# First version of a whole-sequence recurrent sandwich kernel: layernorm, diagonal tanh recurrence and fp8-weight gated FFN, pipelined over 128-step blocks on five engines with hand-written semaphores

A Trainium2 kernel in raw Bass, reviewed for correctness before it was run.

## The reference

~~~python
import numpy as np
import jax
import jax.numpy as jnp
def _softmax(x, axis=-1):
    return jax.nn.softmax(x, axis=axis)
def _gelu(x):
    return jax.nn.gelu(x, approximate=True)
def _silu(x):
    return jax.nn.silu(x)
def _sigmoid(x):
    return jax.nn.sigmoid(x)
def _layernorm(x, axis=-1, eps=1e-05):
    m = jnp.mean(x, axis=axis, keepdims=True)
    v = jnp.var(x, axis=axis, keepdims=True)
    return (x - m) / jnp.sqrt(v + eps)
def _scatter_add(tgt, idx, src, axis=0):
    return tgt.at[idx].add(src)
def _segment_sum(src, seg, n):
    return jax.ops.segment_sum(src, seg, n)
kernel_name = 'mk_sandwich_d1_jaxref_r4_2120cc'
def setup_inputs(seed: int=0):
    np.random.seed(seed)
    _w = jnp.asarray
    def _L0_attn_setup():
        import jax, jax.numpy as jnp
        import numpy as np
        DIM = 512
        HIDDEN = 1024
        BATCH = 4
        SEQ = 512
        key = jax.random.key(seed)
        ks = jax.random.split(key, 4)
        scale_in = 1.0 / np.sqrt(DIM)
        scale_out = 1.0 / np.sqrt(HIDDEN)
        return {'x': jax.random.normal(ks[0], (BATCH, SEQ, DIM), dtype=jnp.float32), 'W_in': jax.random.normal(ks[1], (HIDDEN, DIM), dtype=jnp.float32) * scale_in, 'b_in': jnp.zeros((HIDDEN,), dtype=jnp.float32), 'W_out': jax.random.normal(ks[2], (DIM, HIDDEN), dtype=jnp.float32) * scale_out, 'b_out': jnp.zeros((DIM,), dtype=jnp.float32), 'gamma': jnp.ones((HIDDEN,), dtype=jnp.float32), 'beta': jnp.zeros((HIDDEN,), dtype=jnp.float32)}
    _L0_attn_in = _L0_attn_setup()
    def _L0_ffn_setup():
        import jax, jax.numpy as jnp
        import numpy as np
        B, S, H, I = (1, 64, 512, 1536)
        def _quantized_matmul(x, w, scale):
            wq = w.astype(jnp.float8_e4m3fn).astype(x.dtype)
            y = jnp.einsum('bsi,io->bso', x, wq)
            return y * scale
        key = jax.random.key(seed)
        ks = jax.random.split(key, 7)
        return {'x': jax.random.normal(ks[0], (B, S, H), dtype=jnp.float32), 'gate_w': jax.random.normal(ks[1], (H, I), dtype=jnp.float32) * 0.02, 'up_w': jax.random.normal(ks[2], (H, I), dtype=jnp.float32) * 0.02, 'down_w': jax.random.normal(ks[3], (I, H), dtype=jnp.float32) * 0.02, 'gate_scale': jax.random.uniform(ks[4], (I,), dtype=jnp.float32, minval=0.5, maxval=1.5), 'up_scale': jax.random.uniform(ks[5], (I,), dtype=jnp.float32, minval=0.5, maxval=1.5), 'down_scale': jax.random.uniform(ks[6], (H,), dtype=jnp.float32, minval=0.5, maxval=1.5)}
    _L0_ffn_in = _L0_ffn_setup()
    _d = {'L0_attn_x': _L0_attn_in['x'], 'L0_attn_W_in': _L0_attn_in['W_in'], 'L0_attn_b_in': _L0_attn_in['b_in'], 'L0_attn_W_out': _L0_attn_in['W_out'], 'L0_attn_b_out': _L0_attn_in['b_out'], 'L0_attn_gamma': _L0_attn_in['gamma'], 'L0_attn_beta': _L0_attn_in['beta'], 'L0_ffn_gate_w': _L0_ffn_in['gate_w'], 'L0_ffn_up_w': _L0_ffn_in['up_w'], 'L0_ffn_down_w': _L0_ffn_in['down_w'], 'L0_ffn_gate_scale': _L0_ffn_in['gate_scale'], 'L0_ffn_up_scale': _L0_ffn_in['up_scale'], 'L0_ffn_down_scale': _L0_ffn_in['down_scale']}
    _x0 = _d['L0_attn_x']
    _d['L0_attn_x'] = jax.random.normal(jax.random.fold_in(jax.random.key(seed), 1), (2, 1024, 512), dtype=_x0.dtype)
    del _x0
    return _d
def reference(L0_attn_x, L0_attn_W_in, L0_attn_b_in, L0_attn_W_out, L0_attn_b_out, L0_attn_gamma, L0_attn_beta, L0_ffn_gate_w, L0_ffn_up_w, L0_ffn_down_w, L0_ffn_gate_scale, L0_ffn_up_scale, L0_ffn_down_scale):
    def _L0_attn_ref(x, W_in, b_in, W_out, b_out, gamma, beta):
        import jax, jax.numpy as jnp
        import numpy as np
        DIM = 512
        HIDDEN = 1024
        BATCH = 4
        SEQ = 512
        u = jnp.einsum('bsd,hd->bsh', x, W_in) + b_in
        def step(state, u_t):
            s = jnp.tanh(u_t + state * gamma + beta)
            return (s, s)
        init = jnp.zeros((x.shape[0], W_in.shape[0]), dtype=x.dtype)
        _, states = jax.lax.scan(step, init, jnp.swapaxes(u, 0, 1))
        states = jnp.swapaxes(states, 0, 1)
        y = jnp.einsum('bsh,dh->bsd', states, W_out) + b_out
        return y
    def _L0_ffn_ref(x, gate_w, up_w, down_w, gate_scale, up_scale, down_scale):
        import jax, jax.numpy as jnp
        import numpy as np
        B, S, H, I = (1, 64, 512, 1536)
        def _quantized_matmul(x, w, scale):
            wq = w.astype(jnp.float8_e4m3fn).astype(x.dtype)
            y = jnp.einsum('bsi,io->bso', x, wq)
            return y * scale
        gate = jax.nn.silu(_quantized_matmul(x, gate_w, gate_scale))
        up = _quantized_matmul(x, up_w, up_scale)
        fuse = gate * up
        return _quantized_matmul(fuse, down_w, down_scale)
    x = L0_attn_x
    x = x + _layernorm(_L0_attn_ref(_layernorm(x, axis=-1), L0_attn_W_in, L0_attn_b_in, L0_attn_W_out, L0_attn_b_out, L0_attn_gamma, L0_attn_beta), axis=-1)
    x = x + _layernorm(_L0_ffn_ref(_layernorm(x, axis=-1), L0_ffn_gate_w, L0_ffn_up_w, L0_ffn_down_w, L0_ffn_gate_scale, L0_ffn_up_scale, L0_ffn_down_scale), axis=-1)
    return x
_drawn_inputs = setup_inputs
def setup_inputs(seed=0):
    import zlib
    import numpy as np
    out = dict(_drawn_inputs(seed))
    spreads = {'L0_attn_b_in': (0.0, 0.1),
     'L0_attn_b_out': (0.0, 0.1),
     'L0_attn_gamma': (1.0, 0.2),
     'L0_attn_beta': (0.0, 0.1)}
    factors = {}
    for name, (base, spread) in spreads.items():
        noise = np.random.default_rng([zlib.crc32(name.encode()), seed]).standard_normal(out[name].shape)
        drawn = base * np.exp(spread * noise) if base else spread * noise
        out[name] = jnp.asarray(drawn.astype(out[name].dtype))
    for name, factor in factors.items():
        out[name] = (out[name] * factor).astype(out[name].dtype)
    return out
~~~

## The kernel

A first version; none has passed the check yet.

The kernel runs the full block in chunks of 128 time steps. While one block goes through the serial tanh recurrence, the next block is normalised and projected, the previous one goes through the output projection and FFN, and the one before that is finished and stored. Each step of the recurrence is one VectorE scan over (state, u) pairs and one ScalarE tanh. The FFN weights are rounded to e4m3 on chip by adding and removing a binade-scaled constant, and activations are split into high and low float32r parts. Engines synchronise through token semaphores that the consumer waits on and decrements.

~~~python
from contextlib import ExitStack
import concourse.bass as bass
from concourse import mybir
P = 128
F32 = mybir.dt.float32
F32R = mybir.dt.float32r
I32 = mybir.dt.int32
ALU = mybir.AluOpType
ACT = mybir.ActivationFunctionType
AX_X = mybir.AxisListType.X
LN_EPS = 1e-5
EXPONENT_BITS = 0x7F800000
LEAST_NORMAL = 2.0 ** -6
ROUNDING_CONSTANT = 1.5 * 2.0 ** 20
E4M3FN_OVERFLOW = 464.0
HUGE = 1e38
class Queue:
    def __init__(self):
        self.items = {"sync": [], "tensor": [], "vector": [], "scalar": [], "gpsimd": []}
        self.added = 0
    def add(self, engine, slot, emit, rank=1):
        self.added += 1
        self.items[engine].append((slot, rank, self.added, emit))
    def emit(self, engine, eng, n):
        for _, _, _, emit in sorted(self.items[engine], key=lambda item: item[:3]):
            emit(eng, n)
def take(eng, sem, count=1):
    eng.wait_ge(sem, count)
    eng.sem_inc(sem, -count)
def pass_on(eng, sem):
    eng.sem_inc(sem, 1)
def recurrent_sandwich_kernel(nc, x, w_in_t, w_out_t, b_in, beta, gamma, b_out, gate_w, up_w, down_w,
                              gate_scale, up_scale, down_scale, identity, out):
    batch, seq, dim = x.shape
    hidden = w_in_t.shape[1]
    inner = gate_w.shape[1]
    KD = dim // P
    KH = hidden // P
    KI = inner // P
    T = 128
    NB = seq // T
    CH = KH * batch
    TOK = batch * T
    SLICES = 4
    TS = T // SLICES
    HALF = dim // 2
    assert T == P and TOK == 256 and dim == 512 and seq % T == 0
    x_blocks = x.rearrange("b (n t) d -> n t b d", t=T)
    out_blocks = out.rearrange("b (n t) d -> n t b d", t=T)
    with ExitStack() as ctx:
        def sb(name, shape, dt=F32):
            return ctx.enter_context(nc.sbuf_tensor(name, shape, dt))
        def ps(name, shape):
            return ctx.enter_context(nc.psum_tensor(name, shape, F32))
        def sem(name):
            return ctx.enter_context(nc.semaphore(name))
        w_in_sb = sb("w_in_sb", [P, KD, hidden])
        w_out_sb = sb("w_out_sb", [P, KH, dim])
        gate_q = sb("gate_q", [P, KD, inner], F32R)
        up_q = sb("up_q", [P, KD, inner], F32R)
        down_q = sb("down_q", [P, KI, dim], F32R)
        ident = sb("ident", [P, P])
        b_out_rows = sb("b_out_rows", [P, dim])
        down_scale_rows = sb("down_scale_rows", [P, dim])
        cols = sb("cols", [P, 3, KH])
        u_bias = sb("u_bias", [P, KH])
        gate_scale_raw = sb("gate_scale_raw", [P, KI])
        gate_scale_sb = sb("gate_scale_sb", [P, KI])
        up_scale_sb = sb("up_scale_sb", [P, KI])
        minus_half = sb("minus_half", [P, 2])
        warm = sb("warm", [P, 2])
        factors = sb("factors", [P, CH, 2])
        RAW = 3
        raw = sb("raw", [P, RAW, dim])
        rounder = sb("rounder", [P, RAW, dim])
        pieces = []
        for k in range(KD):
            for w_dram, w_q in ((gate_w, gate_q), (up_w, up_q)):
                for c in range(inner // dim):
                    pieces.append((w_dram[k * P:(k + 1) * P, c * dim:(c + 1) * dim],
                                   w_q[:, k, c * dim:(c + 1) * dim]))
        for i in range(KI):
            pieces.append((down_w[i * P:(i + 1) * P, :], down_q[:, i, :]))
        NP = len(pieces)
        peaks = sb("peaks", [P, NP])
        guard = sb("guard", [P, 4])
        x_in = sb("x_in", [P, batch, dim])
        x_norm_t = sb("x_norm_t", [P, KD, TOK])
        u_rows = sb("u_rows", [P, CH, T])
        pairs = sb("pairs", [P, T, CH, 2])
        states = sb("states", [P, CH, T])
        x_res = sb("x_res", [P, batch, dim])
        y = sb("y", [P, batch, dim])
        x1 = sb("x1", [P, batch, dim])
        x1_norm = sb("x1_norm", [P, batch, dim])
        x1_hi = sb("x1_hi", [P, KD, TOK], F32R)
        x1_lo = sb("x1_lo", [P, KD, TOK], F32R)
        NF = 3
        sigm = sb("sigm", [P, NF, TOK])
        gated = sb("gated", [P, NF, TOK])
        fused = sb("fused", [P, NF, TOK])
        fused_hi = sb("fused_hi", [P, NF, TOK], F32R)
        fused_lo = sb("fused_lo", [P, NF, TOK], F32R)
        z = sb("z", [P, batch, dim])
        stats = {w: sb(f"stats_{w}", [P, batch, 2, nc.vector.BN_STATS_DIM]) for w in "xyrz"}
        mean_var = {w: sb(f"mean_var_{w}", [P, batch, nc.vector.BN_AGGR_DIM]) for w in "xyrz"}
        var_eps = {w: sb(f"var_eps_{w}", [P, batch]) for w in "xyrz"}
        rstd = {w: sb(f"rstd_{w}", [P, batch]) for w in "xyrz"}
        preact = ps("preact", [P, 2, CH, 2])
        wide = [ps(f"wide{i}", [P, 512]) for i in range(4)]
        NG = 3
        gate_up = [ps(f"gate_up{i}", [P, 2, TOK]) for i in range(NG)]
        s_const_in = sem("s_const_in")
        s_small_in = sem("s_small_in")
        s_w_in_in = sem("s_w_in_in")
        s_w_out_in = sem("s_w_out_in")
        s_ident_in = sem("s_ident_in")
        s_raw_in = [sem(f"s_raw_in{i}") for i in range(RAW)]
        s_raw_free = [sem(f"s_raw_free{i}") for i in range(RAW)]
        s_piece_ready = sem("s_piece_ready")
        s_pool_pieces = sem("s_pool_pieces")
        s_pool_self = sem("s_pool_self")
        s_self = {w: sem(f"s_self_{w}") for w in ("x", "y", "r", "z", "fused", "pieces", "setup")}
        s_warm = sem("s_warm")
        s_setup = sem("s_setup")
        s_scale_ready = sem("s_scale_ready")
        s_quantised = sem("s_quantised")
        s_guarded = sem("s_guarded")
        s_x_in = sem("s_x_in")
        s_x_in_free = sem("s_x_in_free")
        s_mv = {w: sem(f"s_mv_{w}") for w in "xyrz"}
        s_rstd = {w: sem(f"s_rstd_{w}") for w in "xyrz"}
        s_x_norm = sem("s_x_norm")
        s_t1 = sem("s_t1")
        s_x_norm_t = sem("s_x_norm_t")
        s_x_norm_t_free = sem("s_x_norm_t_free")
        s_u_psum = sem("s_u_psum")
        s_u_rows = sem("s_u_rows")
        s_u_rows_free = sem("s_u_rows_free")
        s_pairs_u = sem("s_pairs_u")
        s_preact = sem("s_preact")
        s_state = sem("s_state")
        s_slice_done = sem("s_slice_done")
        s_slice_copied = sem("s_slice_copied")
        s_states = sem("s_states")
        s_states_free = sem("s_states_free")
        s_wide_free = [sem(f"s_wide_free{i}") for i in range(4)]
        s_gate_up_free = [sem(f"s_gate_up_free{i}") for i in range(NG)]
        s_y_psum = sem("s_y_psum")
        s_x_res = sem("s_x_res")
        s_x_res_free = sem("s_x_res_free")
        s_y_norm = sem("s_y_norm")
        s_x1 = sem("s_x1")
        s_x1_norm = sem("s_x1_norm")
        s_x1_norm_free = sem("s_x1_norm_free")
        s_t2 = sem("s_t2")
        s_x1_hi = sem("s_x1_hi")
        s_x1_split = sem("s_x1_split")
        s_x1_split_free = sem("s_x1_split_free")
        s_gate_up = sem("s_gate_up")
        s_sigm = sem("s_sigm")
        s_fused = sem("s_fused")
        s_fused_free = sem("s_fused_free")
        s_fused_split = sem("s_fused_split")
        s_fused_split_free = sem("s_fused_split_free")
        s_z_psum = sem("s_z_psum")
        s_z_norm = sem("s_z_norm")
        s_out_ready = sem("s_out_ready")
        s_out_stored = sem("s_out_stored")
        def ln_stats(q, slot, w, src, b):
            for half in range(2):
                def halves(eng, n, half=half):
                    eng.bn_stats(stats[w][:, b, half, :], src[:, b, half * HALF:(half + 1) * HALF]).then_inc(
                        s_self[w], 1)
                q.add("vector", slot + half, halves)
            def aggregate(eng, n):
                take(eng, s_self[w], 2)
                eng.bn_aggr(mean_var[w][:, b, :], stats[w][:, b, :, :].rearrange("p h s -> p (h s)")).then_inc(
                    s_mv[w], 1)
            q.add("vector", slot + 2, aggregate)
            def root(eng, n):
                take(eng, s_mv[w])
                eng.tensor_scalar(var_eps[w][:, b:b + 1], mean_var[w][:, b, 1:2], LN_EPS, 1.0, ALU.add,
                                  ALU.mult).then_inc(s_pool_self, 1)
                take(eng, s_pool_self)
                eng.tensor_tensor(rstd[w][:, b:b + 1], var_eps[w][:, b:b + 1], minus_half[:, 0:1],
                                  ALU.pow).then_inc(s_rstd[w], 1)
            q.add("gpsimd", slot + 2, root)
        def ln_apply(eng, w, dst, src, b):
            take(eng, s_rstd[w])
            return eng.tensor_scalar(dst[:, b, :], src[:, b, :], mean_var[w][:, b, 0:1], rstd[w][:, b:b + 1],
                                     ALU.subtract, ALU.mult)
        def setup(q):
            def loads(eng, n):
                eng.dma_start(x_in[:, :, :], x_blocks[0]).then_inc(s_x_in, 16)
                eng.dma_start(ident[:, :], identity).then_inc(s_ident_in, 16)
                eng.dma_start(cols[:, 0, :], b_in).then_inc(s_small_in, 16)
                eng.dma_start(cols[:, 1, :], beta).then_inc(s_small_in, 16)
                eng.dma_start(cols[:, 2, :], gamma).then_inc(s_small_in, 16)
                eng.dma_start(gate_scale_raw[:, :], gate_scale).then_inc(s_const_in, 16)
                eng.dma_start(up_scale_sb[:, :], up_scale).then_inc(s_const_in, 16)
                eng.dma_start(w_in_sb[:, :, :], w_in_t.rearrange("(k p) h -> p k h", p=P)).then_inc(s_w_in_in, 16)
            q.add("sync", 0, loads)
            def late_loads(eng, n):
                eng.dma_start(b_out_rows[:, :], b_out.to_broadcast([P, dim])).then_inc(s_const_in, 16)
                eng.dma_start(down_scale_rows[:, :], down_scale.to_broadcast([P, dim])).then_inc(s_const_in, 16)
                eng.dma_start(w_out_sb[:, :, :], w_out_t.rearrange("(k p) d -> p k d", p=P)).then_inc(s_w_out_in, 16)
            q.add("sync", 1, late_loads)
            def first_vector(eng, n):
                eng.memset(warm[:, :], 0.0).then_inc(s_warm, 1)
                eng.memset(factors[:, :, :], 0.0).then_inc(s_self["setup"], 1)
                eng.memset(pairs[:, 0, :, :], 0.0).then_inc(s_self["setup"], 1)
                take(eng, s_self["setup"], 2)
                pass_on(eng, s_setup)
            q.add("vector", 0, first_vector)
            def first_pool(eng, n):
                eng.memset(minus_half[:, :], -0.5).then_inc(s_pool_self, 1)
                take(eng, s_pool_self)
                take(eng, s_setup)
            q.add("gpsimd", 0, first_pool)
            def small_vector(eng, n):
                take(eng, s_small_in, 48)
                eng.tensor_tensor(u_bias[:, :], cols[:, 0, :], cols[:, 1, :], ALU.add).then_inc(s_self["setup"], 1)
                for b in range(batch):
                    eng.tensor_copy(factors[:, b:CH:batch, 1], cols[:, 2, :]).then_inc(s_self["setup"], 1)
                take(eng, s_self["setup"], 1 + batch)
                pass_on(eng, s_scale_ready)
            q.add("vector", 3, small_vector)
            def warm_up(eng, n):
                take(eng, s_warm)
                eng.activation(warm[:, 0:1], warm[:, 1:2], ACT.Sigmoid)
                take(eng, s_scale_ready)
            q.add("scalar", 0, warm_up)
        def by_pool(i):
            return i % 3 != 2
        LAST_POOL_PIECE = max(i for i in range(NP) if by_pool(i))
        def convert(q, i, slot):
            src, dst = pieces[i]
            r = i % RAW
            on_pool = by_pool(i)
            def load(eng, n):
                take(eng, s_raw_free[r])
                eng.dma_start(raw[:, r, :], src).then_inc(s_raw_in[r], 16)
            q.add("sync", slot, load)
            def binade(eng, n):
                take(eng, s_raw_in[r], 16)
                eng.tensor_scalar(rounder[:, r, :].bitcast(I32), raw[:, r, :].bitcast(I32), EXPONENT_BITS, None,
                                  ALU.bitwise_and).then_inc(s_self["pieces"], 1)
            q.add("vector", slot, binade)
            def peak(eng, n):
                eng.tensor_reduce(peaks[:, i:i + 1], raw[:, r, :], AX_X, ALU.max,
                                  apply_absolute_value=True).then_inc(s_self["pieces"], 1)
            q.add("vector", slot + 1, peak)
            def constant(eng, n):
                take(eng, s_self["pieces"], 2)
                eng.tensor_scalar(rounder[:, r, :], rounder[:, r, :], LEAST_NORMAL, ROUNDING_CONSTANT, ALU.max,
                                  ALU.mult).then_inc(s_piece_ready if on_pool else s_self["pieces"], 1)
            q.add("vector", slot + 2, constant)
            def add_constant(eng, n):
                me = s_pool_self if on_pool else s_self["pieces"]
                take(eng, s_piece_ready if on_pool else s_self["pieces"])
                eng.tensor_tensor(raw[:, r, :], raw[:, r, :], rounder[:, r, :], ALU.add).then_inc(me, 1)
            def take_off(eng, n):
                me = s_pool_self if on_pool else s_self["pieces"]
                take(eng, me)
                ins = eng.tensor_tensor(dst, raw[:, r, :], rounder[:, r, :], ALU.subtract)
                if i < NP - RAW:
                    ins.then_inc(s_raw_free[r], 1)
                else:
                    ins.then_inc(me, 1)
                    take(eng, me)
                    if i == LAST_POOL_PIECE:
                        pass_on(eng, s_pool_pieces)
            who = "gpsimd" if on_pool else "vector"
            q.add(who, slot + 3, add_constant)
            q.add(who, slot + (3 if on_pool else 4), take_off)
        def finish_weights(q, slot):
            def steps(eng, n):
                def step(ins):
                    ins.then_inc(s_self["pieces"], 1)
                    take(eng, s_self["pieces"])
                step(eng.tensor_reduce(guard[:, 0:1], peaks[:, :], AX_X, ALU.max))
                step(eng.tensor_scalar(guard[:, 1:2], guard[:, 0:1], E4M3FN_OVERFLOW, E4M3FN_OVERFLOW, ALU.max,
                                       ALU.subtract))
                step(eng.tensor_scalar(guard[:, 2:3], guard[:, 1:2], HUGE, HUGE, ALU.mult, ALU.mult))
                step(eng.tensor_scalar(guard[:, 3:4], guard[:, 2:3], 0.0, None, ALU.mult))
                step(eng.tensor_scalar(gate_scale_sb[:, :], gate_scale_raw[:, :], guard[:, 3:4], None, ALU.add))
                pass_on(eng, s_guarded)
                take(eng, s_pool_pieces)
                pass_on(eng, s_quantised)
            q.add("vector", slot, steps)
        def before(q, at, load_next, first=False):
            for b in range(batch):
                if b == 0:
                    def arrived(eng, n):
                        take(eng, s_x_in, 16)
                    q.add("vector", at["ln1"], arrived)
                ln_stats(q, at["ln1"] + 3 * b, "x", x_in, b)
            for b in range(batch):
                def norm(eng, n, b=b):
                    ln_apply(eng, "x", x_in, x_in, b).then_inc(s_x_norm, 1)
                q.add("vector", at["ln1"] + 10 + 2 * b, norm)
            if load_next is not None:
                def load(eng, n):
                    take(eng, s_x_in_free)
                    if isinstance(n, int):
                        src = x_blocks[load_next(n)]
                    else:
                        src = x_blocks[bass.ds(load_next(n), 1)].rearrange("o t b d -> (o t) b d")
                    eng.dma_start(x_in[:, :, :], src).then_inc(s_x_in, 16)
                q.add("sync", at["t1"] + 5, load)
            for b in range(batch):
                bank = 2 + b
                def transposes(eng, n, b=b, bank=bank):
                    if first and b == 0:
                        take(eng, s_ident_in, 16)
                    take(eng, s_x_norm)
                    take(eng, s_wide_free[bank])
                    for k in range(KD):
                        ins = eng.transpose(wide[bank][:, k * P:(k + 1) * P], x_in[:, b, k * P:(k + 1) * P],
                                            ident[:, :])
                    ins.then_inc(s_t1, 1)
                q.add("tensor", at["t1"] + b, transposes)
                for half in range(2):
                    def copy(eng, n, b=b, bank=bank, half=half):
                        if half == 0:
                            take(eng, s_t1)
                            if b == 0:
                                take(eng, s_x_norm_t_free)
                            if b == batch - 1:
                                pass_on(eng, s_x_in_free)
                        ks = slice(half * KD // 2, (half + 1) * KD // 2)
                        ins = eng.copy(x_norm_t[:, ks, b * P:(b + 1) * P],
                                       wide[bank][:, half * HALF:(half + 1) * HALF].rearrange(
                                           "p (k t) -> p k t", t=P))
                        if half == 1:
                            ins.then_inc(s_x_norm_t, 1)
                    q.add("scalar", at["t1"] + 3 + 2 * b + half, copy)
            for m in range(KH // 2):
                bank = m % 2
                def project(eng, n, m=m, bank=bank):
                    if m == 0:
                        if first:
                            take(eng, s_w_in_in, 16)
                        take(eng, s_x_norm_t, batch)
                        for b in range(batch):
                            pass_on(eng, s_wide_free[2 + b])
                    take(eng, s_wide_free[bank])
                    for jj in range(2):
                        j = 2 * m + jj
                        for k in range(KD):
                            ins = eng.matmul(wide[bank][:, jj * TOK:(jj + 1) * TOK],
                                             w_in_sb[:, k, j * P:(j + 1) * P], x_norm_t[:, k, :],
                                             start=(k == 0), stop=(k == KD - 1))
                    ins.then_inc(s_u_psum, 1)
                q.add("tensor", at["u"] + 7 * m, project)
                for jj in range(2):
                    def add_bias(eng, n, m=m, bank=bank, jj=jj):
                        j = 2 * m + jj
                        if jj == 0:
                            take(eng, s_u_psum)
                            if m == 0:
                                take(eng, s_u_rows_free)
                            if m == KH // 2 - 1:
                                pass_on(eng, s_x_norm_t_free)
                        ins = eng.activation(u_rows[:, j * batch:(j + 1) * batch, :].rearrange("p b t -> p (b t)"),
                                             wide[bank][:, jj * TOK:(jj + 1) * TOK], ACT.Identity,
                                             bias=u_bias[:, j:j + 1])
                        if jj == 1:
                            ins.then_inc(s_wide_free[bank] if m < KH // 2 - 1 else s_u_rows, 1)
                    q.add("scalar", at["u"] + 7 * (m + 1) + jj, add_bias)
            def relay_u(eng, n):
                take(eng, s_u_rows)
                pass_on(eng, s_wide_free[(KH // 2 - 1) % 2])
            q.add("gpsimd", at["pairs"], relay_u)
        def place_u(q, slot, s):
            def place(eng, n):
                ts = slice(s * TS, (s + 1) * TS)
                ins = eng.tensor_scalar(pairs[:, ts, :, 1].rearrange("p t c -> p c t"), u_rows[:, :, ts], 0.0, 1.0,
                                          ALU.add, ALU.mult)
                if s < SLICES - 1:
                    ins.then_inc(s_pairs_u, 1)
                else:
                    ins.then_inc(s_pool_self, 1)
                    take(eng, s_pool_self)
                    pass_on(eng, s_pairs_u)
                    pass_on(eng, s_u_rows_free)
            q.add("gpsimd", slot, place)
        def recurrence(q):
            for t in range(T):
                def pre_activation(eng, n, t=t):
                    if t:
                        eng.wait_ge(s_state, t)
                    if t % TS == 0:
                        if t:
                            pass_on(eng, s_slice_done)
                        take(eng, s_pairs_u)
                    eng.tensor_tensor_scan(preact[:, t % 2, :, :].rearrange("p c k -> p (c k)"),
                                           factors[:, :, :].rearrange("p c k -> p (c k)"),
                                           pairs[:, t, :, :].rearrange("p c k -> p (c k)"), 0.0, ALU.mult,
                                           ALU.add).then_inc(s_preact, 1)
                q.add("vector", t, pre_activation, rank=-2)
                def state(eng, n, t=t):
                    if t % TS == 0:
                        take(eng, s_slice_copied)
                    eng.wait_ge(s_preact, t + 1)
                    eng.activation(pairs[:, (t + 1) % T, :, 0], preact[:, t % 2, :, 1], ACT.Tanh).then_inc(s_state, 1)
                q.add("scalar", t, state, rank=-1)
            def end_vector(eng, n):
                take(eng, s_state, T)
                pass_on(eng, s_slice_done)
            q.add("vector", T, end_vector, rank=2)
            q.add("scalar", T, lambda eng, n: eng.sem_inc(s_preact, -T), rank=2)
        def copy_states(q, slot, s):
            def collect(eng, n):
                take(eng, s_slice_done)
                if s == 0:
                    take(eng, s_states_free)
                first, last = s * TS + 1, (s + 1) * TS + 1
                end = min(last, T)
                ins = eng.tensor_scalar(states[:, :, first - 1:end - 1],
                                        pairs[:, first:end, :, 0].rearrange("p t c -> p c t"), 0.0, 1.0, ALU.add,
                                        ALU.mult)
                if last > T:
                    ins = eng.tensor_scalar(states[:, :, T - 1:T],
                                            pairs[:, 0:1, :, 0].rearrange("p t c -> p c t"), 0.0, 1.0, ALU.add,
                                            ALU.mult)
                    ins.then_inc(s_pool_self, 1)
                    take(eng, s_pool_self)
                    pass_on(eng, s_states)
                    pass_on(eng, s_slice_copied)
                else:
                    ins.then_inc(s_slice_copied, 1)
            q.add("gpsimd", slot, collect)
        def after(q, at, first=False):
            def load_residual(eng, n):
                take(eng, s_x_res_free)
                if isinstance(n, int):
                    src = x_blocks[n - 1]
                else:
                    src = x_blocks[bass.ds(n - 1, 1)].rearrange("o t b d -> (o t) b d")
                eng.dma_start(x_res[:, :, :], src).then_inc(s_x_res, 16)
            q.add("sync", 0, load_residual)
            for b in range(batch):
                start = at["y"] + 15 * b
                def project(eng, n, b=b):
                    if b == 0:
                        if first:
                            take(eng, s_w_out_in, 16)
                        take(eng, s_states)
                    take(eng, s_wide_free[b])
                    for j in range(KH):
                        ins = eng.matmul(wide[b][:, :], states[:, j * batch + b, :], w_out_sb[:, j, :],
                                         start=(j == 0), stop=(j == KH - 1))
                    ins.then_inc(s_y_psum, 1)
                q.add("tensor", start, project)
                for half in range(2):
                    def add_bias(eng, n, b=b, half=half):
                        hs = slice(half * HALF, (half + 1) * HALF)
                        if half == 0:
                            take(eng, s_y_psum)
                            if b == batch - 1:
                                pass_on(eng, s_states_free)
                        eng.tensor_tensor(y[:, b, hs], wide[b][:, hs], b_out_rows[:, hs],
                                          ALU.add).then_inc(s_self["y"], 1)
                    q.add("vector", start + 16 + half, add_bias)
                def free_bank(eng, n, b=b):
                    take(eng, s_self["y"], 2)
                    pass_on(eng, s_wide_free[b])
                q.add("vector", start + 18, free_bank)
                ln_stats(q, start + 18, "y", y, b)
                def norm(eng, n, b=b):
                    ln_apply(eng, "y", y, y, b).then_inc(s_y_norm, 1)
                q.add("vector", start + 24, norm)
                def residual(eng, n, b=b):
                    take(eng, s_y_norm)
                    if b == 0:
                        take(eng, s_x_res, 16)
                    eng.tensor_tensor(x1[:, b, :], y[:, b, :], x_res[:, b, :], ALU.add).then_inc(s_x1, 1)
                q.add("gpsimd", start + 24, residual)
                def arrived(eng, n, b=b):
                    take(eng, s_x1)
                    if b == batch - 1:
                        pass_on(eng, s_x_res_free)
                q.add("vector", start + 28, arrived)
                ln_stats(q, start + 28, "r", x1, b)
                def norm2(eng, n, b=b):
                    take(eng, s_x1_norm_free)
                    ln_apply(eng, "r", x1_norm, x1, b).then_inc(s_x1_norm, 1)
                q.add("vector", start + 34, norm2)
                bank = 2 + b
                t2 = at["t2"][b]
                def transposes(eng, n, b=b, bank=bank):
                    take(eng, s_x1_norm)
                    take(eng, s_wide_free[bank])
                    for k in range(KD):
                        ins = eng.transpose(wide[bank][:, k * P:(k + 1) * P], x1_norm[:, b, k * P:(k + 1) * P],
                                            ident[:, :])
                    ins.then_inc(s_t2, 1)
                q.add("tensor", t2, transposes)
                for half in range(2):
                    ks = slice(half * KD // 2, (half + 1) * KD // 2)
                    def high(eng, n, b=b, bank=bank, half=half, ks=ks):
                        if half == 0:
                            take(eng, s_t2)
                            pass_on(eng, s_x1_norm_free)
                            if b == 0:
                                take(eng, s_x1_split_free)
                        eng.copy(x1_hi[:, ks, b * P:(b + 1) * P],
                                 wide[bank][:, half * HALF:(half + 1) * HALF].rearrange("p (k t) -> p k t", t=P)
                                 ).then_inc(s_x1_hi, 1)
                    q.add("scalar", t2 + 2 + half, high)
                for half in range(2):
                    ks = slice(half * KD // 2, (half + 1) * KD // 2)
                    def low(eng, n, b=b, bank=bank, half=half, ks=ks):
                        if half == 0:
                            take(eng, s_x1_hi, 2)
                        ins = eng.tensor_tensor(
                            x1_lo[:, ks, b * P:(b + 1) * P],
                            wide[bank][:, half * HALF:(half + 1) * HALF].rearrange("p (k t) -> p k t", t=P),
                            x1_hi[:, ks, b * P:(b + 1) * P].bitcast(F32), ALU.subtract)
                        if half == 1:
                            ins.then_inc(s_x1_split, 1)
                    q.add("vector", t2 + 4 + half, low)
            def gate_up_chunk(i):
                g = i % NG
                slot = at["ffn"] + int(i * at["chunk"])
                def products(eng, n):
                    if i == 0:
                        take(eng, s_x1_split, batch)
                        for b in range(batch):
                            pass_on(eng, s_wide_free[2 + b])
                        if first:
                            take(eng, s_quantised)
                    take(eng, s_gate_up_free[g])
                    for v, w_q in enumerate((gate_q, up_q)):
                        for k in range(KD):
                            for part in (x1_hi, x1_lo):
                                ins = eng.matmul(gate_up[g][:, v, :], w_q[:, k, i * P:(i + 1) * P], part[:, k, :],
                                                 start=(k == 0 and part is x1_hi),
                                                 stop=(k == KD - 1 and part is x1_lo))
                    ins.then_inc(s_gate_up, 1)
                q.add("tensor", slot, products)
                f = i % NF
                def sigmoid(eng, n):
                    if first and i == 0:
                        take(eng, s_guarded)
                    take(eng, s_gate_up)
                    if i == KI - 1:
                        pass_on(eng, s_x1_split_free)
                    eng.activation(sigm[:, f, :], gate_up[g][:, 0, :], ACT.Sigmoid,
                                   scale=gate_scale_sb[:, i:i + 1]).then_inc(s_sigm, 1)
                q.add("scalar", slot + 5, sigmoid)
                def silu(eng, n):
                    take(eng, s_sigm)
                    eng.scalar_tensor_tensor(out=gated[:, f, :], in0=gate_up[g][:, 0, :],
                                             scalar=gate_scale_sb[:, i:i + 1], in1=sigm[:, f, :], op0=ALU.mult,
                                             op1=ALU.mult).then_inc(s_self["fused"], 1)
                q.add("vector", slot + 6, silu)
                def times_up(eng, n):
                    take(eng, s_self["fused"])
                    take(eng, s_fused_free)
                    eng.scalar_tensor_tensor(out=fused[:, f, :], in0=gate_up[g][:, 1, :],
                                             scalar=up_scale_sb[:, i:i + 1], in1=gated[:, f, :], op0=ALU.mult,
                                             op1=ALU.mult).then_inc(s_fused, 1)
                q.add("vector", slot + 7, times_up)
                def split(eng, n):
                    take(eng, s_fused)
                    pass_on(eng, s_gate_up_free[g])
                    take(eng, s_fused_split_free)
                    eng.tensor_scalar(fused_hi[:, f, :], fused[:, f, :], 0.0, 1.0, ALU.add,
                                      ALU.mult).then_inc(s_pool_self, 1)
                    take(eng, s_pool_self)
                    eng.tensor_tensor(fused_lo[:, f, :], fused[:, f, :], fused_hi[:, f, :].bitcast(F32),
                                      ALU.subtract).then_inc(s_pool_self, 1)
                    take(eng, s_pool_self)
                    pass_on(eng, s_fused_free)
                    pass_on(eng, s_fused_split)
                q.add("gpsimd", slot + 7, split)
            def down_chunk(i, slot):
                f = i % NF
                def products(eng, n):
                    take(eng, s_fused_split)
                    for b in range(batch):
                        if i == 0:
                            take(eng, s_wide_free[2 + b])
                        for part in (fused_hi, fused_lo):
                            ins = eng.matmul(wide[2 + b][:, :], part[:, f, b * P:(b + 1) * P], down_q[:, i, :],
                                             start=(i == 0 and part is fused_hi),
                                             stop=(i == KI - 1 and part is fused_lo))
                        if i == KI - 1:
                            ins.then_inc(s_z_psum, 1)
                    if i < KI - 1:
                        ins.then_inc(s_fused_split_free, 1)
                q.add("tensor", slot, products)
            LAG = 2
            for i in range(KI):
                gate_up_chunk(i)
                if i >= LAG:
                    down_chunk(i - LAG, at["ffn"] + int(i * at["chunk"]) + 2)
            for i in range(KI - LAG, KI):
                down_chunk(i, at["ffn"] + int((KI - 1) * at["chunk"]) + 8)
        def tail(q, start):
            for b in range(batch):
                at_b = start + 6 * b
                for half in range(2):
                    def rescale(eng, n, b=b, half=half):
                        hs = slice(half * HALF, (half + 1) * HALF)
                        if half == 0 and b == 0:
                            take(eng, s_out_stored, 16)
                        if half == 0:
                            take(eng, s_z_psum)
                            if b == batch - 1:
                                pass_on(eng, s_fused_split_free)
                        eng.tensor_tensor(z[:, b, hs], wide[2 + b][:, hs], down_scale_rows[:, hs],
                                          ALU.mult).then_inc(s_self["z"], 1)
                    q.add("vector", at_b + half, rescale)
                def free_bank(eng, n, b=b):
                    take(eng, s_self["z"], 2)
                    pass_on(eng, s_wide_free[2 + b])
                q.add("vector", at_b + 2, free_bank)
                ln_stats(q, at_b + 2, "z", z, b)
                def norm(eng, n, b=b):
                    ln_apply(eng, "z", z, z, b).then_inc(s_z_norm, 1)
                q.add("vector", at_b + 9, norm)
                def residual(eng, n, b=b):
                    take(eng, s_z_norm)
                    ins = eng.tensor_tensor(z[:, b, :], z[:, b, :], x1[:, b, :], ALU.add)
                    if b == batch - 1:
                        ins.then_inc(s_out_ready, 1)
                q.add("gpsimd", at_b + 9, residual)
            def store(eng, n):
                take(eng, s_out_ready)
                if isinstance(n, int):
                    dst = out_blocks[n - 2]
                else:
                    dst = out_blocks[bass.ds(n - 2, 1)].rearrange("o t b d -> (o t) b d")
                eng.dma_start(dst, z[:, :, :]).then_inc(s_out_stored, 16)
            q.add("sync", start + 16, store)
        AT_BEFORE = {"ln1": 14, "t1": 30, "u": 33, "pairs": 62}
        AT_AFTER = {"y": 0, "t2": (47, 61), "ffn": 63, "chunk": 5.2}
        START_BEFORE = {"ln1": 0, "t1": 20, "u": 22, "pairs": 60}
        def period(n, scan, next_block, last_block, finished, load_next=None, pieces_at=None):
            q = Queue()
            if last_block:
                copy_states(q, 0, SLICES - 1)
            if scan:
                place_u(q, 0, SLICES - 1)
                recurrence(q)
                for s in range(SLICES - 1):
                    copy_states(q, (s + 1) * TS, s)
            if finished:
                tail(q, 1)
            if next_block:
                before(q, AT_BEFORE, load_next)
                for s in range(SLICES - 1):
                    place_u(q, max(AT_BEFORE["pairs"], (s + 1) * TS), s)
            if last_block:
                after(q, AT_AFTER, first=(n == 1))
            if pieces_at:
                for i, slot in pieces_at:
                    convert(q, i, slot)
            return q
        start = Queue()
        setup(start)
        before(start, START_BEFORE, lambda n: 1, first=True)
        for s in range(SLICES - 1):
            place_u(start, START_BEFORE["pairs"], s)
        EARLY = 10
        for i in range(EARLY):
            convert(start, i, 22 + 5 * i)
        def first_period():
            q = period(0, True, True, False, False, lambda n: 2)
            for i in range(EARLY, NP):
                convert(q, i, int((i - EARLY) * 4.6))
            return q
        periods = [(start, 0, 1), (first_period(), 0, 1)]
        second = period(1, True, True, True, False, lambda n: n + 2)
        second.add("vector", 0, lambda eng, n: take(eng, s_const_in, 64), rank=-3)
        finish_weights(second, 20)
        periods.append((second, 1, 1))
        periods.append((period(2, True, True, True, True, lambda n: n + 2), 2, NB - 4))
        periods.append((period(NB - 2, True, True, True, True), NB - 2, 1))
        periods.append((period(NB - 1, True, False, True, True), NB - 1, 1))
        periods.append((period(NB, False, False, True, True), NB, 1))
        periods.append((period(NB + 1, False, False, False, True), NB + 1, 1))
        def run(name, eng):
            for q, n, turns in periods:
                if turns == 1:
                    q.emit(name, eng, n)
                else:
                    with eng.Fori(n, n + turns) as turn:
                        q.emit(name, eng, turn)
        block = ctx.enter_context(nc.Block())
        @block.sync
        def _(eng):
            for s in s_raw_free + [s_x_res_free]:
                eng.sem_inc(s, 1)
            run("sync", eng)
            take(eng, s_out_stored, 16)
        @block.tensor
        def _(eng):
            for s in s_wide_free + s_gate_up_free:
                eng.sem_inc(s, 1)
            run("tensor", eng)
        @block.vector
        def _(eng):
            for s, count in ((s_x1_norm_free, batch), (s_fused_free, NF), (s_out_stored, 16)):
                eng.sem_inc(s, count)
            run("vector", eng)
        @block.scalar
        def _(eng):
            for s, count in ((s_x_norm_t_free, 1), (s_u_rows_free, 1), (s_x1_split_free, 1),
                             (s_slice_copied, SLICES)):
                eng.sem_inc(s, count)
            run("scalar", eng)
        @block.gpsimd
        def _(eng):
            for s, count in ((s_states_free, 1), (s_fused_split_free, NF)):
                eng.sem_inc(s, count)
            run("gpsimd", eng)
def kernel(**inputs):
    import numpy as _np
    import concourse.bacc as _bacc
    from concourse import mybir as _mybir
    from concourse.bass_utils import run_bass_kernel_spmd as _run
    a = {name: _np.asarray(value) for name, value in inputs.items()}
    def columns(v):
        return _np.ascontiguousarray(v.reshape(-1, P).T)
    arrays = {
        "x": a["L0_attn_x"],
        "w_in_t": a["L0_attn_W_in"].T,
        "w_out_t": a["L0_attn_W_out"].T,
        "b_in": columns(a["L0_attn_b_in"]),
        "beta": columns(a["L0_attn_beta"]),
        "gamma": columns(a["L0_attn_gamma"]),
        "b_out": a["L0_attn_b_out"].reshape(1, -1),
        "gate_w": a["L0_ffn_gate_w"],
        "up_w": a["L0_ffn_up_w"],
        "down_w": a["L0_ffn_down_w"],
        "gate_scale": columns(a["L0_ffn_gate_scale"]),
        "up_scale": columns(a["L0_ffn_up_scale"]),
        "down_scale": a["L0_ffn_down_scale"].reshape(1, -1),
        "identity": _np.eye(P, dtype=_np.float32),
    }
    arrays = {name: _np.ascontiguousarray(value) for name, value in arrays.items()}
    nc = _bacc.Bacc("TRN2", target_bir_lowering=False, num_devices=1)
    args = [nc.dram_tensor(name, v.shape, _mybir.dt.from_np(v.dtype), kind="ExternalInput").ap()
            for name, v in arrays.items()]
    shape = a["L0_attn_x"].shape
    args.append(nc.dram_tensor("out", shape, _mybir.dt.float32, kind="ExternalOutput").ap())
    recurrent_sandwich_kernel(nc, *args)
    r = _run(nc, [arrays], core_ids=[0])
    return r.results[0]["out"]
~~~

## The check

The check is the build for the chip, then a run in the instruction-level simulator with its race detector on. The run must end, and the outputs must be finite and agree with the reference within bounds. The ways it can end:

A. it passes
B. a data race: two accesses to the same memory (SBUF, PSUM or DRAM) that nothing orders, a PSUM bank conflict among them
C. a semaphore race: a wait that different increments can meet, or an increment or clear that is not ordered with a wait and can change what the wait sees
D. deadlock or hang: instructions wait on each other for ever, whether the build finds the cycle, the simulator stops, or the run times out
E. NaN or inf turns up in an output or on the way
F. wrong values: finite, but they differ from the reference by more than the check allows
G. a read of memory that was never written or still holds another tile's data, or an access out of bounds
H. the build refuses the kernel: no space, an operand or instruction that the hardware rules do not allow, or a check of the builder such as low-precision accumulation
I. the chip stops the program with an error

## The review, before the run

**Recurrence (`pairs`, `preact`).**
- Scan t waits `s_state >= t`. Tanh t waits `s_preact >= t + 1` and writes `pairs[:, (t + 1) % T, :, 0]`. This is strictly serial, so the PSUM bank of `preact` never has two users.
- The factors (0, gamma) give `0*prev + s`, then `gamma*s + u`, which is the reference step.
- Vector takes `s_state` by T before the next period. Scalar's `sem_inc(s_preact, -T)` may land after the next scan's +1, but only scalar waits there, and it does so after its own decrement.

**Reuse of `pairs`.**
- `place_u(s)` overwrites u only after `copy_states(s)` has taken `s_slice_done`. At slots 64 and 96 `copy_states` is queued first.
- Tanh at t = 0, 32, 64, 96 takes `s_slice_copied`. Four initial credits cover period 0. Period 1 needs copies 0 to 2 from period 0, and copy 3 from its own slot 0.
- `place_u` writes index 1 of each pair while tanh writes index 0. Tanh 95 and `place_u(3)` write disjoint elements.

**PSUM.**
- `preact`, four `wide` and three `gate_up` tensors make exactly eight banks, provided `preact` is padded to a whole bank.
- `s_wide_free[i]` is a single token. Its incrementers are scalar, the pool relay, vector and PE itself, and each follows the take.
- In the t2 stage vector's `low` waits for both scalar halves. PE frees banks 2 and 3 only after `take(eng, s_x1_split, batch)`.
- Two groups in one bank (`jj`, `v`) run one after the other. The Trainium skill, "PSUM — Partial Sum Buffer", says `first_mm` clears bits and not data, so the finished half survives.

**FFN rings.**
- NF = NG = 3 and KI = 12, so slots line up across blocks.
- `s_fused_split_free` starts at 3. Downs 0 to 10 give 11 and the next tail gives 1, against 12 takes.
- Vector's increment follows `s_z_psum`, so it comes after PE's earlier increments. PE's next one comes after vector frees `wide[3]`.
- `sigm[f]` is protected through `s_gate_up_free`, because g equals f.

**Same-engine read after write.** Statistics, `y`, `z`, `gated`, `rounder`, `raw`, `fused_hi` and the guard chain all take a self semaphore first. `mean_var` and `x1` return through another engine.

**DMA.** Loads of `x_in` wait for both transposes. `s_out_stored` gets 16 + 8×16 and is taken nine times. Small loads share semaphores, but each wait asks for the full total (48, 64).

**Deadlock.** Producers sit at lower slots than consumers, apart from PE slot 33 (scalar slot 36) and PE slot 63 (vector slot 66). Nothing those producers need lies later on PE. The last blocks drain correctly: stores are for n − 2 and x loads stop at block 7.

**Weights.** `1.5 * 2**20 * 2**e` has ulp `2**(e-3)`, which is e4m3 spacing. The floor of `2**-6` handles subnormals. The guard evaluates to 0 for these weights. `s_raw_free[r]` has one producer per r, because `by_pool` depends on i % 3.

**Closures and layouts.** Loop variables are bound by default arguments or function parameters. Column c = j·batch + b is used consistently in `u_rows`, `factors` and `states`.

**SBUF.** The tensors sum to about 209.5 KB per partition. The Trainium skill, "SBUF — State Buffer", leaves about 208 KiB (212,992 bytes) usable. It fits with roughly 3 KB spare.

**Least trust.** The builder's acceptance of less usual forms: `ALU.pow` on GpSimd, float32r outputs from GpSimd, the integer immediate `EXPONENT_BITS`, negative `sem_inc`, and bank padding of `preact`. Next is the detector's treatment of interleaved elements in `pairs` and of decrementing takes. No line of the code contradicts any of these.

Chances: A 0.60, B 0.08, C 0.05, D 0.04, E 0.01, F 0.06, G 0.02, H 0.12, I 0.02.

Forecast: A

## The result

The version passed the check.

## Why

The build and the simulated run with the race detector both passed. No earlier try and no run with a part left out is shown, so the reasons below come from reading the code; every slip named is not run.

**Recurrence.** Scan t does `eng.wait_ge(s_state, t)` and tanh t does `eng.wait_ge(s_preact, t + 1)`, so VectorE and ScalarE never use the `preact` bank at once. `take(eng, s_state, T)` and `eng.sem_inc(s_preact, -T)` bring both counts back, which a loop of four turns needs. Without the second, the next turn's tanh waits would already be met and tanh could run ahead of its scan.

**Reuse of `pairs`.** `place_u` for a slice may overwrite u only after the scans of that slice. On GpSimd, `copy_states` for slices 1 and 2 shares slots 64 and 96 with `place_u`. It is queued first and begins with `take(eng, s_slice_done)`. Adding `place_u` first would let the next block's u land before the scans had read the old one.

Tanh at steps 0, 32, 64 and 96 takes `s_slice_copied`. Four starting credits cover period 0, and each later period gets three copies from the period before and one from its own slot 0. The tanh and `place_u` writes touch index 0 and index 1 of the pair. The detector did not object.

**Bare increments.** `pass_on` is not tied to the completion of an engine instruction. Where it publishes a write, a wait on that write stands before it, as in `take(eng, s_pool_self)` before `pass_on(eng, s_pairs_u)`. Without that take, scan 96 could read u while the last slice was still being written.

**Shared self semaphores.** `s_self["z"]` counts two rescales and then two statistics halves per batch. With `at_b = start + 6 * b` the uses fall in slots 1 to 5 and 7 to 11, so they do not mix. With a step of 2 the second batch's first rescale, in slot 3, would come before the first batch's second statistics half in slot 4, and its increment could count towards the take of the aggregate in slot 5.

Equal slots are settled by rank and then by insertion order. `free_bank` shares a slot with the first `bn_stats` and is added first, so its `take(eng, s_self["z"], 2)` covers the reads. Weight piece 17 starts at `int(7 * 4.6)` = 32, so its last VectorE step is at slot 36. Piece 18 starts at `int(8 * 4.6)` = 36. The sort puts piece 17's step first because it was added first.

**Banks and rings.** Each `wide` bank has one token, and the consumers' work has completed before it returns. `s_fused_split_free` starts at 3. Eleven down products and one tail return twelve credits per block against twelve takes.

**Weights.** `ROUNDING_CONSTANT = 1.5 * 2.0 ** 20` times the binade gives a step of 2^(e−3), the e4m3 spacing, and the floor `2.0 ** -6` gives the subnormal step. With a factor of 1.0 instead of 1.5, negative weights would fall into the binade below and be rounded on a grid twice as fine.

**Space.** The SBUF tensors sum to about 209,500 bytes per partition against about 212,992 usable.

**Not settled.** The result does not show how `preact`, 256 bytes and allocated first in PSUM, is padded so that the `wide` tensors keep to single banks. It gives neither the numerical margin nor how finely the detector separates the pair elements.

## On a chip

The Trainium skill, "ScalarE: Activation LUTs", describes tanh and sigmoid as piecewise cubics with error budgets of 4 and 40 ULP, and this kernel feeds tanh back through 1024 steps. How far that error, and the float32r products, move the output is not shown.

## The review in hindsight

The forecast was right. The deciding step was counting the credits of the rings it named over a whole period: "Downs 0 to 10 give 11 and the next tail gives 1, against 12 takes". With it went the check of slot order between producers and consumers, which named two exceptions and followed them by hand. It missed two more in the start queue, PE slot 22 (scalar slot 26) and scalar slot 0 (vector slot 3), and some producers share their consumer's slot; none of these closes a cycle. Those two narrowed the room for deadlock and reuse faults.

The operand forms listed under least trust, such as `ALU.pow` on GpSimd and the negative `sem_inc`, were left open as builder questions, and the build and the run accepted them.

One real gap: "take a self semaphore first" was stated for statistics, `z` and `raw` without checking that several uses share one semaphore. That depends on slot spacing and on insertion order at equal slots, for example `free_bank` against `ln_stats`. The code is right there, but the review did not show it. It also named one tanh and `place_u` pair with disjoint elements, although tanh 127 and the next block's `place_u(0)` have the same relation at step 0.

## What to carry to other kernels

In a kernel synchronised by hand with counting tokens, add up increments and takes of every semaphore over one full loop turn and check that it returns to its starting value. Before each bare increment that publishes a write or frees a buffer, look for a wait on the completion of that write or of the reads of that buffer, because a sequencer increment does not show that the engine has finished. Where the instruction order comes from a sort on slot numbers, work out the ties and the spacing of stages that share a semaphore.
